# Finer first-layer waits, a reordered solo edge step, and a regrouped planning section

A Trainium2 kernel in raw Bass, reviewed for correctness before it was run.

## The reference

~~~python
import numpy as np
import jax
import jax.numpy as jnp
def _softmax(x, axis=-1):
    return jax.nn.softmax(x, axis=axis)
def _gelu(x):
    return jax.nn.gelu(x, approximate=True)
def _silu(x):
    return jax.nn.silu(x)
def _sigmoid(x):
    return jax.nn.sigmoid(x)
def _layernorm(x, axis=-1, eps=1e-05):
    m = jnp.mean(x, axis=axis, keepdims=True)
    v = jnp.var(x, axis=axis, keepdims=True)
    return (x - m) / jnp.sqrt(v + eps)
def _scatter_add(tgt, idx, src, axis=0):
    return tgt.at[idx].add(src)
def _segment_sum(src, seg, n):
    return jax.ops.segment_sum(src, seg, n)
kernel_name = 'mk_gnn_preln_d1_gnn_r32_904e82'
def setup_inputs(seed: int=0):
    np.random.seed(seed)
    _w = jnp.asarray
    def _rec_inputs():
        import jax
        import jax.numpy as jnp
        _gk = jax.random.key(seed)
        x = -0.000202 + 1 * jax.random.normal(jax.random.fold_in(_gk, 1), (50000, 128), jnp.float32)
        src = jax.random.randint(jax.random.fold_in(_gk, 2), (25000,), 0, 50000, jnp.int32)
        dst = jax.random.randint(jax.random.fold_in(_gk, 3), (25000,), 0, 50000, jnp.int32)
        _o = jnp.argsort(dst, stable=True)
        src = src[_o]
        dst = dst[_o]
        edge_attr_128 = -9.77346e-05 + 0.999888 * jax.random.normal(jax.random.fold_in(_gk, 12), (25000, 128), jnp.float32)
        return (x, src, dst, edge_attr_128)
    x, src, dst, edge_attr_128 = _rec_inputs()
    def _L0_gnn_setup():
        import jax, jax.numpy as jnp
        import numpy as np
        N, E = (50000, 12500)
        OBJ_D, REL_D, EFF_D, HID = (128, 128, 128, 256)
        def _mlp_params(key, in_d, hid, out_d, scale=0.02):
            k1, k2 = jax.random.split(key)
            return (jax.random.normal(k1, (in_d, hid), jnp.float32) * scale, jnp.zeros((hid,), jnp.float32), jax.random.normal(k2, (hid, out_d), jnp.float32) * scale, jnp.zeros((out_d,), jnp.float32))
        def _mlp(x, w1, b1, w2, b2):
            h = jax.nn.relu(x @ w1 + b1)
            return h @ w2 + b2
        key = jax.random.key(seed)
        ks = jax.random.split(key, 7)
        objects = jax.random.normal(ks[0], (N, OBJ_D), jnp.float32)
        relations = jax.random.normal(ks[1], (E, REL_D), jnp.float32)
        senders = jax.random.randint(ks[2], (E,), 0, N, jnp.int32)
        receivers = jax.random.randint(ks[3], (E,), 0, N, jnp.int32)
        re_w1, re_b1, re_w2, re_b2 = _mlp_params(ks[4], 2 * OBJ_D + REL_D, HID, EFF_D)
        oe_w1, oe_b1, oe_w2, oe_b2 = _mlp_params(ks[5], OBJ_D, HID, EFF_D)
        ea_w1, ea_b1, ea_w2, ea_b2 = _mlp_params(ks[6], EFF_D + OBJ_D, HID, OBJ_D)
        return dict(objects=objects, relations=relations, senders=senders, receivers=receivers, re_w1=re_w1, re_b1=re_b1, re_w2=re_w2, re_b2=re_b2, oe_w1=oe_w1, oe_b1=oe_b1, oe_w2=oe_w2, oe_b2=oe_b2, ea_w1=ea_w1, ea_b1=ea_b1, ea_w2=ea_w2, ea_b2=ea_b2)
    _L0_gnn_all = _L0_gnn_setup()
    _L0_gnn_in = {k: v for k, v in _L0_gnn_all.items() if k in ('re_w1', 're_b1', 're_w2', 're_b2', 'oe_w1', 'oe_b1', 'oe_w2', 'oe_b2', 'ea_w1', 'ea_b1', 'ea_w2', 'ea_b2')}
    del _L0_gnn_all
    return {'x': x, 'src': src, 'dst': dst, 'edge_attr_128': edge_attr_128, 'L0_gnn_re_w1': _L0_gnn_in['re_w1'], 'L0_gnn_re_b1': _L0_gnn_in['re_b1'], 'L0_gnn_re_w2': _L0_gnn_in['re_w2'], 'L0_gnn_re_b2': _L0_gnn_in['re_b2'], 'L0_gnn_oe_w1': _L0_gnn_in['oe_w1'], 'L0_gnn_oe_b1': _L0_gnn_in['oe_b1'], 'L0_gnn_oe_w2': _L0_gnn_in['oe_w2'], 'L0_gnn_oe_b2': _L0_gnn_in['oe_b2'], 'L0_gnn_ea_w1': _L0_gnn_in['ea_w1'], 'L0_gnn_ea_b1': _L0_gnn_in['ea_b1'], 'L0_gnn_ea_w2': _L0_gnn_in['ea_w2'], 'L0_gnn_ea_b2': _L0_gnn_in['ea_b2']}
def reference(x, src, dst, edge_attr_128, L0_gnn_re_w1, L0_gnn_re_b1, L0_gnn_re_w2, L0_gnn_re_b2, L0_gnn_oe_w1, L0_gnn_oe_b1, L0_gnn_oe_w2, L0_gnn_oe_b2, L0_gnn_ea_w1, L0_gnn_ea_b1, L0_gnn_ea_w2, L0_gnn_ea_b2):
    import jax
    import jax.numpy as jnp
    def _L0_gnn_ref(objects, relations, senders, receivers, re_w1, re_b1, re_w2, re_b2, oe_w1, oe_b1, oe_w2, oe_b2, ea_w1, ea_b1, ea_w2, ea_b2):
        import jax, jax.numpy as jnp
        import numpy as np
        N, E = (50000, 12500)
        OBJ_D, REL_D, EFF_D, HID = (128, 128, 128, 256)
        def _mlp_params(key, in_d, hid, out_d, scale=0.02):
            k1, k2 = jax.random.split(key)
            return (jax.random.normal(k1, (in_d, hid), jnp.float32) * scale, jnp.zeros((hid,), jnp.float32), jax.random.normal(k2, (hid, out_d), jnp.float32) * scale, jnp.zeros((out_d,), jnp.float32))
        def _mlp(x, w1, b1, w2, b2):
            h = jax.nn.relu(x @ w1 + b1)
            return h @ w2 + b2
        _obj_enc = _mlp(objects, oe_w1, oe_b1, oe_w2, oe_b2)
        rel_inputs = jnp.concatenate([objects[senders], objects[receivers], relations], axis=-1)
        rel_effects = _mlp(rel_inputs, re_w1, re_b1, re_w2, re_b2)
        agg_effects = jax.ops.segment_sum(rel_effects, receivers, num_segments=objects.shape[0])
        effect_inputs = jnp.concatenate([objects, agg_effects], axis=-1)
        updated_objects = _mlp(effect_inputs, ea_w1, ea_b1, ea_w2, ea_b2)
        return updated_objects
    h = jnp.maximum(_layernorm(x, axis=-1), 0.0)
    x = x + _L0_gnn_ref(h, edge_attr_128, src, dst, L0_gnn_re_w1, L0_gnn_re_b1, L0_gnn_re_w2, L0_gnn_re_b2, L0_gnn_oe_w1, L0_gnn_oe_b1, L0_gnn_oe_w2, L0_gnn_oe_b2, L0_gnn_ea_w1, L0_gnn_ea_b1, L0_gnn_ea_w2, L0_gnn_ea_b2)
    return x
_drawn_inputs = setup_inputs
def setup_inputs(seed=0):
    import zlib
    import numpy as np
    out = dict(_drawn_inputs(seed))
    spreads = {'L0_gnn_re_b1': (0.0, 0.8),
     'L0_gnn_re_b2': (0.0, 2.0),
     'L0_gnn_oe_b1': (0.0, 0.1),
     'L0_gnn_oe_b2': (0.0, 0.1),
     'L0_gnn_ea_b1': (0.0, 0.404),
     'L0_gnn_ea_b2': (0.0, 0.1)}
    factors = {'edge_attr_128': 8.0, 'L0_gnn_re_w1': 8.0, 'L0_gnn_re_w2': 8.0}
    for name, (base, spread) in spreads.items():
        noise = np.random.default_rng([zlib.crc32(name.encode()), seed]).standard_normal(out[name].shape)
        drawn = base * np.exp(spread * noise) if base else spread * noise
        out[name] = jnp.asarray(drawn.astype(out[name].dtype))
    for name, factor in factors.items():
        out[name] = (out[name] * factor).astype(out[name].dtype)
    return out
~~~

## The kernel before

This version passed the check below.

Parts that the change does not touch are left out, as marked.

~~~python
import concourse.bass as bass
from concourse import mybir
from contextlib import ExitStack
P = 128
F32 = mybir.dt.float32
F32R = mybir.dt.float32r
I32 = mybir.dt.int32
ALU = mybir.AluOpType
ACT = mybir.ActivationFunctionType
AX = mybir.AxisListType
def gnn_program(nc, x, src, dst, ea, re_w1, re_b1, re_w2, re_b2, ea_w1, ea_b1, ea_w2, ea_b2, out):
    N, D = x.shape
    E = src.shape[0]
    HID = re_w1.shape[1]
    C = HID // P
    T = 4
    G = T * P
    EG = E // G
    EDGE_TAIL = E - G
    DONE = (EG * G - EDGE_TAIL) // T
    NP = N // (2 * G)
    NODE_TAIL = N - 2 * G
    SPARE = N
    EPS = 1e-5
    LOADS = 16 * (3 + C)
    LAG = 3
    FIRST = 4
    MOST = EG - 4
    STRIP = 2 * G
    STRIPS = EG - 1 - FIRST
    LOW = N - STRIPS * STRIP
    LOW_PARTS = 2
    PARTS = 24
    SHIFT = STRIP.bit_length() - 1
    assert (EG * G - EDGE_TAIL) % T == 0 and D == P and EG * G < E and NP * 2 * G < N and NP == EG
    assert FIRST > LAG and STRIP == 1 << SHIFT and LOW % LOW_PARTS == 0
    agg = nc.dram_tensor("agg", [N + P, D], F32, kind="Internal").ap()
    ctx = ExitStack()
    with ctx:
        def sb(name, shape, dt=F32):
            return ctx.enter_context(nc.sbuf_tensor(name, shape, dt))
        def ps(name, shape):
            return ctx.enter_context(nc.psum_tensor(name, shape, F32))
        def sem(name):
            return ctx.enter_context(nc.semaphore(name))
        w1 = [sb("w1e", [P, 3, HID]), sb("w1n", [P, 2, HID])]
        w1hi = [sb("w1e_hi", [P, 3, HID], F32R), sb("w1n_hi", [P, 2, HID], F32R)]
        w1lo = [sb("w1e_lo", [P, 3, HID], F32R), sb("w1n_lo", [P, 2, HID], F32R)]
        w2 = [sb("w2e", [P, C, D]), sb("w2n", [P, C, D])]
        b1 = [sb("b1e", [P, C]), sb("b1n", [P, C])]
# ... lines 51 to 56 left out
        ZQ = 1024
        zeros = sb("zeros", [P, ZQ])
        dst_rows = sb("dst_rows", [EG + 1, G], I32)
        least = sb("least", [EG + 1, 1], I32)
        least_pair = sb("least_pair", [EG + 1, 1], I32)
        group_no = sb("group_no", [EG + 1, 1])
        most = sb("most", [EG + 1, 3], I32)
        most_strip = sb("most_strip", [EG + 1, 1], I32)
        ahead = sb("ahead", [EG + 1, 1])
        need = sb("need", [EG + 1, 3])
        plan = sb("plan", [1, 8])
        waits = sb("waits", [1, EG + 1])
        WAITS = 7
        ctrl = sb("ctrl", [1, WAITS + EG + 1], I32)
        src_all = sb("src_all", [P, EG + 1, T], I32)
        dst_all = sb("dst_all", [P, EG + 1, T], I32)
        gidx = [sb(f"gidx{b}", [P, 2, T], I32) for b in range(2)]
        sidx_new = sb("sidx_new", [P, T], I32)
        sidx = sb("sidx", [P, T], I32)
        gath = [sb(f"gath{b}", [P, 2, T, D]) for b in range(2)]
        ea_in = [sb(f"ea_in{b}", [P, T, D]) for b in range(2)]
        dst_bc = sb("dst_bc", [P, 2, G], I32)
        dstf = sb("dstf", [P, EG + 1, T])
        off = sb("off", [P, EG + 1, T])
        same = sb("same", [P, T, P], F32R)
        masked = sb("masked", [P, T, P])
        repeats = sb("repeats", [P, T])
        off2 = sb("off2", [P, T])
        rel = sb("rel", [P, T, D])
        rel_parts = sb("rel_parts", [P, T, 2, D], F32R)
        losum = sb("losum", [P, T, D])
        relsum_new = sb("relsum_new", [P, T, D])
        relsum = [sb(f"relsum{b}", [P, T, D]) for b in range(2)]
        tiles = [2 * T, T, T]
        parts = [3, 2, 2]
        h = [sb(f"h{r}", [P, tiles[r], D]) for r in range(3)]
        st = [sb(f"st{r}", [P, tiles[r], 6]) for r in range(3)]
        mv = [sb(f"mv{r}", [P, tiles[r], 2]) for r in range(3)]
        sd = [sb(f"sd{r}", [P, tiles[r]]) for r in range(3)]
        rs = [sb(f"rs{r}", [P, tiles[r]]) for r in range(3)]
        shift = [None] + [sb(f"shift{r}", [P, T]) for r in (1, 2)]
        hi = [sb(f"hi{r}", [P, parts[r], G], F32R) for r in range(3)]
        lo = [sb(f"lo{r}", [P, parts[r], G], F32R) for r in range(3)]
        hid = [sb(f"hid{r}", [P, C, G]) for r in range(3)]
        xin = [None] + [sb(f"xin{r}", [P, T, D]) for r in (1, 2)]
        xb = [None] + [sb(f"xb{r}", [P, T, D]) for r in (1, 2)]
        agg_in = [None] + [sb(f"agg_in{r}", [P, T, D]) for r in (1, 2)]
        res = [None] + [sb(f"res{r}", [P, T, D]) for r in (1, 2)]
        tps = [ps(f"tps{b}", [P, G]) for b in range(3)]
        l1ps = [ps(f"l1ps{c}", [P, G]) for c in range(C)]
        l2ps = ps("l2ps", [P, G])
        sumps = [ps(f"sumps{b}", [P, G]) for b in range(2)]
        loaded = [sem("loaded_e"), sem("loaded_n")]
        first_idx = sem("first_idx")
# ... lines 111 to 118 left out
        split = [sem("split_e"), sem("split_n")]
        planning = sem("planning")
        need_set = sem("need_set")
        need_turned = sem("need_turned")
        ctrl_set = sem("ctrl_set")
        gidx_set = sem("gidx_set")
        gathered = [[sem(f"gathered{b}_{k}") for k in range(T)] for b in range(2)]
# ... lines 126 to 146 left out
        inverse = [sem(f"inverse{r}") for r in range(3)]
        shift_set = [None] + [sem(f"shift_set{r}") for r in (1, 2)]
        normed = [sem(f"normed{r}") for r in range(3)]
        transposed = [sem(f"transposed{r}") for r in range(3)]
        hi_set = [sem(f"hi_set{r}") for r in range(3)]
        lo_set = [sem(f"lo_set{r}") for r in range(3)]
        x_loaded = [None] + [sem(f"x_loaded{r}") for r in (1, 2)]
        xb_set = [None] + [sem(f"xb_set{r}") for r in (1, 2)]
        agg_loaded = [None] + [sem(f"agg_loaded{r}") for r in (1, 2)]
        agg_used = [None] + [sem(f"agg_used{r}") for r in (1, 2)]
        stored = [None] + [sem(f"stored{r}") for r in (1, 2)]
        l1_done = sem("l1_done")
        hid_set = sem("hid_set")
# ... lines 160 to 165 left out
        def tiled(t):
            return t[:, :].rearrange("p (k f) -> p k f", k=T)
        def half(b, part):
            return sumps[b][:, :].rearrange("p (k h f) -> p k h f", k=2, h=2)[:, :, part, :]
        def wait(eng, s, value):
            if not isinstance(value, int) or value > 0:
                eng.wait_ge(s, value)
        def read_plan(eng):
            eng.wait_ge(ctrl_set, 1)
            lead = FIRST + eng.value_load(ctrl[0:1, 0:1], min_val=0, max_val=EG + 1 - FIRST)
            bound = FIRST + eng.value_load(ctrl[0:1, 1:2], min_val=0, max_val=EG - 1 - FIRST)
            alone = 1 + eng.value_load(ctrl[0:1, 2:3], min_val=0, max_val=EG - FIRST)
            joint = eng.value_load(ctrl[0:1, 3:4], min_val=0, max_val=EG - 1 - FIRST)
            return eng.snap(lead), eng.snap(bound), eng.snap(alone), joint
        def nothing(*_):
            pass
        def run(eng, edge_step, enter, step, enter_pairs, pair_step):
            for e in range(FIRST):
                edge_step(e)
            lead, bound, alone, joint = read_plan(eng)
            with eng.If(lead > FIRST):
                with eng.Fori(FIRST, bound) as e:
                    edge_step(e)
            with eng.If(lead < EG + 1):
# ... lines 190 to 222 left out
        def _(sp):
# ... lines 224 to 261 left out
            load_weights(0, re_w1, re_b1, re_w2, re_b2)
            sp.dma_start(dst_rows[0:EG, :], dst[0:EG * G].rearrange("(g n) -> g n", n=G)).then_inc(rows_loaded, 16)
            sp.dma_start(dst_rows[EG:EG + 1, :], dst[EDGE_TAIL:E].unsqueeze(0)).then_inc(rows_loaded, 16)
            sp.wait_ge(gathered[0][T - 2], 32)
            for side, t in ((src, src_all), (dst, dst_all)):
# ... lines 267 to 276 left out
            load_ea(2, 2 * G)
            sp.wait_ge(ctrl_set, 1)
            in_strips = sp.value_load(ctrl[0:1, 4:5], min_val=0, max_val=1)
            zeroed_end = sp.value_load(ctrl[0:1, 5:6], min_val=1, max_val=16 * STRIPS + 1)
# ... lines 281 to 285 left out
            def zero_strip(e):
                with sp.If(in_strips > 0):
                    sp.wait_ge(zeroed, 16 * (e - FIRST) + 1)
                    zero(LOW + (e - FIRST) * STRIP, STRIP, zeroed)
            def edge_step(e):
# ... lines 291 to 323 left out
        def _(pool):
# ... lines 325 to 329 left out
            nc.gpsimd.iota(spare[:, :], pattern=[[0, 1]], base=SPARE, channel_multiplier=1,
                           allow_small_or_imprecise_dtypes=True).then_inc(consts, 1)
            nc.gpsimd.iota(group_no[:, :], pattern=[[0, 1]], base=0, channel_multiplier=1,
                           allow_small_or_imprecise_dtypes=True).then_inc(consts, 1)
            pool.wait_ge(consts, 5)
            nc.gpsimd.affine_select(out=ident[:, :], in_=ident[:, :], compare_op=ALU.not_equal, fill=1.0,
# ... lines 336 to 347 left out
            def gather(e, k):
                b, n = slot(e)
                prior = before(e)
                if not isinstance(e, int) or prior >= 0:
                    pool.wait_ge(normed[0], T * prior + k + 1)
                pool.sem_inc(pool_passed, 1)
                for s in range(2):
                    nc.gpsimd.indirect_dma_start(
                        gath[b][:, s, k, :], None, x,
                        bass.IndirectOffsetOnAxis(ap=gidx[b][:, s, k:k + 1], axis=0)).then_inc(gathered[b][k], 16)
            def scatter(e, k):
                if k == 0:
# ... lines 360 to 364 left out
                    pool.wait_ge(sidx_kept, e + 1)
                    if isinstance(e, int) and e == 0:
                        pool.wait_ge(ctrl_set, 1)
                        pool.wait_ge(low_zeroed, 16 * (LOW_PARTS + 1))
                        pool.wait_ge(all_zeroed, pool.value_load(ctrl[0:1, 6:7], min_val=1, max_val=16 * PARTS + 1))
                    pool.sem_inc(pool_passed, 1)
                    strips_needed = pool.value_load(ctrl[0:1, bass.ds(WAITS + e, 1)], min_val=1, max_val=16 * STRIPS + 1)
                    pool.wait_ge(zeroed, strips_needed)
                wait(pool, scattered, 16 * (T * e + k))
                pool.sem_inc(pool_passed, 1)
                nc.gpsimd.indirect_dma_start(
                    agg, bass.IndirectOffsetOnAxis(ap=sidx[:, k:k + 1], axis=0),
                    relsum[sum_buffer(e)][:, k, :], None, compute_op=ALU.add).then_inc(scattered, 16)
            def keep_x(r, j, before):
                pool.wait_ge(x_loaded[r], 16 * (j + 1))
                pool.wait_ge(results, before)
                nc.gpsimd.tensor_tensor(xb[r][:, :, :], xin[r][:, :, :],
                                        b2n[:, :].unsqueeze(1).to_broadcast([P, T, D]), ALU.add).then_inc(xb_set[r], 1)
            copy_gidx(0)
            for k in range(T):
# ... lines 385 to 388 left out
            pool.wait_ge(idx_loaded, 64)
            def edge_step(e, joint=False):
                more = not isinstance(e, int) or e + 2 <= EG
                mixed = joint or early(e)
                if more and mixed:
                    copy_gidx(e + 2)
                for k in range(T):
                    if not isinstance(e, int) or e > 0:
                        scatter(e - 1, k)
                    if more and mixed:
                        gather(e + 2, k)
                if more and not mixed:
                    copy_gidx(e + 2)
                    for k in range(T):
                        gather(e + 2, k)
            def step(e, j, kind):
                pool.wait_ge(loaded[1], LOADS)
                keep_x(1, j, e + 2 * j - 1)
                keep_x(2, j, e + 2 * j)
                edge_step(e, joint=True)
            def keep_pair(j):
                keep_x(1, j, turn_alone(j) - 1)
# ... lines 411 to 421 left out
        def _(pe):
            def transpose_edges(e):
                b, n = slot(e)
                pe.wait_ge(ea_loaded[b], 16 * n)
                for k in range(T):
                    last = nc.tensor.transpose(tps[2][:, k * P:(k + 1) * P], ea_in[b][:, k, :], ident[:, :])
                last.then_inc(ea_used, 1)
                for k in range(T):
                    pe.wait_ge(normed[0], T * e + k + 1)
                    for s in range(2):
                        last = nc.tensor.transpose(tps[s][:, k * P:(k + 1) * P], h[0][:, s * T + k, :], ident[:, :])
                last.then_inc(transposed[0], 1)
            def transpose_nodes(r, j):
                pe.wait_ge(agg_loaded[r], 16 * (j + 1))
                for k in range(T):
                    last = nc.tensor.transpose(tps[1][:, k * P:(k + 1) * P], agg_in[r][:, k, :], ident[:, :])
                last.then_inc(agg_used[r], 1)
                pe.wait_ge(normed[r], T * (j + 1))
                for k in range(T):
                    last = nc.tensor.transpose(tps[0][:, k * P:(k + 1) * P], h[r][:, k, :], ident[:, :])
                last.then_inc(transposed[r], 1)
            def layer1(r, n, turn, c):
                K = parts[r]
                w = min(r, 1)
                wait(pe, hid_set, C * (turn - 1) + c + 1 if not isinstance(turn, int) or turn > 0 else 0)
                if c == 0:
                    pe.wait_ge(hi_set[r], K * (n + 1))
                for q in range(K):
                    for part, first in ((w1hi[w], True), (w1lo[w], False)):
                        nc.tensor.matmul(l1ps[c][:, :], part[:, q, c * P:(c + 1) * P], hi[r][:, q, :],
                                         start=(q == 0 and first), stop=False)
                if c == 0:
                    pe.wait_ge(lo_set[r], n + 1)
                for q in range(K):
                    last = nc.tensor.matmul(l1ps[c][:, :], w1hi[w][:, q, c * P:(c + 1) * P], lo[r][:, q, :],
                                            start=False, stop=(q == K - 1))
                last.then_inc(l1_done, 1)
            def layer2(r, turn):
                pe.wait_ge(hid_set, C * (turn + 1))
                wait(pe, results, turn)
                w = w2[min(r, 1)]
                for k in range(T):
                    for c in range(C):
                        last = nc.tensor.matmul(l2ps[:, k * P:(k + 1) * P], hid[r][:, c, k * P:(k + 1) * P],
                                                w[:, c, :], start=(c == 0), stop=(c == C - 1))
                last.then_inc(l2_done, 1)
            def sum_same(e):
                pe.wait_ge(rello_set, e + 1)
                pe.wait_ge(same_set, e + 1)
                wait(pe, relnew_set, e)
                for k in range(T):
                    last = nc.tensor.matmul(sumps[k // 2][:, k % 2 * 2 * D:(k % 2 + 1) * 2 * D], same[:, k, :],
                                            rel_parts[:, k, :, :], start=True, stop=True)
                last.then_inc(summed, 1)
            def edge_step(e):
                layer1(0, e, e, 0)
                if not isinstance(e, int) or e > 0:
                    sum_same(e - 1)
                layer1(0, e, e, 1)
                layer2(0, e)
                if not isinstance(e, int) or e < EG:
                    transpose_edges(e + 1)
            def step(e, j, kind):
# ... lines 485 to 501 left out
            def pair_step(j, kind):
# ... lines 503 to 511 left out
                layer2(2, turn + 1)
            pe.wait_ge(consts, 7)
            pe.wait_ge(need_set, 1)
            for n in range(3):
                last = nc.tensor.transpose(sumps[0][0:1, n * P:n * P + EG + 1], need[:, n:n + 1], ident[0:EG + 1, 0:EG + 1])
            last.then_inc(need_turned, 1)
            transpose_edges(0)
            pe.wait_ge(loaded[0], LOADS)
            pe.wait_ge(split[0], 1)
            def enter(lead, edges):
                pe.wait_ge(split[1], 1)
                sum_same(lead - 1)
            run(pe, edge_step, enter, step, enter_pairs, pair_step)
        @block.scalar
        def _(act):
# ... lines 527 to 529 left out
            def high_edges(e):
                act.wait_ge(ea_used, e + 1)
                nc.scalar.activation(hi[0][:, 2, :], tps[2][:, :], ACT.Copy).then_inc(hi_set[0], 1)
                act.wait_ge(transposed[0], e + 1)
                for q in range(2):
                    nc.scalar.activation(hi[0][:, q, :], tps[q][:, :], ACT.Relu).then_inc(hi_set[0], 1)
            def high_nodes(r, j):
                act.wait_ge(agg_used[r], j + 1)
                nc.scalar.activation(hi[r][:, 1, :], tps[1][:, :], ACT.Copy).then_inc(hi_set[r], 1)
                act.wait_ge(transposed[r], j + 1)
                nc.scalar.activation(hi[r][:, 0, :], tps[0][:, :], ACT.Relu).then_inc(hi_set[r], 1)
            def hidden(r, turn, c, before):
                act.wait_ge(l1_done, C * turn + c + 1)
                if c == 0:
                    wait(act, l2_done, before)
                b = b1[min(r, 1)]
                nc.scalar.activation(hid[r][:, c, :], l1ps[c][:, :], ACT.Relu, bias=b[:, c:c + 1]).then_inc(hid_set, 1)
            def normalise(r, j):
# ... lines 548 to 556 left out
            def low_sums(e):
                act.wait_ge(summed, e + 1)
                wait(act, relnew_set, e)
                for b in range(2):
                    last = nc.scalar.activation(losum[:, 2 * b:2 * b + 2, :], half(b, 1), ACT.Copy)
                last.then_inc(losum_set, 1)
            def sums(e):
                act.wait_ge(relnew_set, e + 1)
                wait(act, scattered, 16 * T * (max(e - 1, 0) if early(e) else e))
                nc.scalar.activation(relsum[sum_buffer(e)][:, :, :], relsum_new[:, :, :], ACT.Copy).then_inc(relsum_set, 1)
            act.wait_ge(consts, 7)
            deviations(0, 0)
            high_edges(0)
            act.wait_ge(loaded[0], LOADS)
            def edge_step(e):
                more = not isinstance(e, int) or e < EG
                hidden(0, e, 0, e)
                if not isinstance(e, int) or e > 0:
                    low_sums(e - 1)
                    sums(e - 1)
                hidden(0, e, 1, e)
                if more:
                    deviations(0, e + 1)
                    high_edges(e + 1)
                high_rel(e, e)
                if isinstance(e, int) and e == FIRST - 1:
                    for r in (1, 2):
                        deviations(r, 0)
                    normalise(1, 0)
            def enter(lead, edges):
                act.wait_ge(loaded[1], LOADS)
                low_sums(lead - 1)
                sums(lead - 1)
            def step(e, j, kind):
                turn = e + 2 * j
                hidden(0, turn, 0, turn)
                high_nodes(1, j)
                normalise(2, j)
                if kind < 2:
                    deviations(0, e + 1)
                hidden(0, turn, 1, turn)
                hidden(1, turn + 1, 0, turn)
# ... lines 599 to 608 left out
                normalise(1, j + 1)
                sums(e)
            def enter_pairs(j):
                high_nodes(1, j)
# ... lines 613 to 629 left out
        def _(dve):
            def statistics(r, n):
                for t in range(tiles[r]):
                    if r == 0 and t % 2 == 0:
                        b, count = slot(n)
                        dve.wait_ge(gathered[b][t // 2], 32 * count)
                    if r and t == 0:
                        dve.wait_ge(x_loaded[r], 16 * (n + 1))
                    last = nc.vector.bn_stats(st[r][:, t, :], source(r, n, t))
# ... lines 639 to 650 left out
            def normalise_edges(e):
                dve.wait_ge(inverse[0], e + 1)
                for t in range(2 * T):
                    last = nc.vector.tensor_scalar(h[0][:, (t % 2) * T + t // 2, :], source(0, e, t), mv[0][:, t, 0:1],
                                                   rs[0][:, t:t + 1], ALU.subtract, ALU.mult)
                    if t % 2:
                        last.then_inc(normed[0], 1)
            def shifts(r, j):
                dve.wait_ge(inverse[r], j + 1)
                nc.vector.scalar_tensor_tensor(out=shift[r][:, :], in0=mv[r][:, :, 0], scalar=-1.0, in1=rs[r][:, :],
                                               op0=ALU.mult, op1=ALU.mult).then_inc(shift_set[r], 1)
            def mark_same(e, tail=False):
                b, n = slot(e)
                dve.wait_ge(bc_loaded[b], 16 * n)
                if tail:
                    nc.vector.memset(dst_bc[:, b, 0:DONE * T], -1).then_inc(tail_cut, 1)
                    dve.wait_ge(tail_cut, 1)
                wait(dve, summed, e)
                nc.vector.tensor_tensor(same[:, :, :], dst_bc[:, b, :].rearrange("p (q k) -> p k q", k=T),
                                        dstf[:, e, :].unsqueeze(2).to_broadcast([P, T, P]), ALU.is_equal).then_inc(same_set, 1)
            def rows_to_add(e):
                dve.wait_ge(same_set, e + 1)
                for k in range(T):
                    last = nc.vector.tensor_tensor_reduce(masked[:, k, :], same[:, k, :], earlier[:, :], 1.0, 0.0,
                                                          ALU.mult, ALU.add, repeats[:, k:k + 1])
                last.then_inc(repeats_set, 1)
                dve.wait_ge(repeats_set, e + 1)
                nc.vector.scalar_tensor_tensor(out=off2[:, :], in0=repeats[:, :], scalar=0.5, in1=off[:, e, :],
                                               op0=ALU.is_ge, op1=ALU.mult).then_inc(off2_set, 1)
                dve.wait_ge(off2_set, e + 1)
                wait(dve, sidx_kept, e)
                nc.vector.tensor_tensor(sidx_new[:, :], off2[:, :], dstf[:, e, :], ALU.add).then_inc(sidx_set, 1)
            def low_edges(e):
                for n, q in enumerate((2, 0, 1)):
                    dve.wait_ge(hi_set[0], 3 * e + n + 1)
                    if q == 2:
                        nc.vector.tensor_tensor(lo[0][:, q, :], tps[q][:, :], hi[0][:, q, :].bitcast(F32), ALU.subtract)
                    else:
                        last = nc.vector.scalar_tensor_tensor(out=lo[0][:, q, :], in0=tps[q][:, :], scalar=0.0,
                                                              in1=hi[0][:, q, :].bitcast(F32), op0=ALU.max, op1=ALU.subtract)
                last.then_inc(lo_set[0], 1)
            def low_nodes(r, j):
                dve.wait_ge(hi_set[r], 2 * j + 1)
                nc.vector.tensor_tensor(lo[r][:, 1, :], tps[1][:, :], hi[r][:, 1, :].bitcast(F32), ALU.subtract)
                dve.wait_ge(hi_set[r], 2 * j + 2)
                nc.vector.scalar_tensor_tensor(out=lo[r][:, 0, :], in0=tps[0][:, :], scalar=0.0,
                                               in1=hi[r][:, 0, :].bitcast(F32), op0=ALU.max, op1=ALU.subtract).then_inc(lo_set[r], 1)
            def edge_results(e, turn):
                dve.wait_ge(l2_done, turn + 1)
                wait(dve, relhi_set, e)
                wait(dve, rello_set, e)
                nc.vector.tensor_tensor(rel[:, :, :], tiled(l2ps),
                                        b2e[:, :].unsqueeze(1).to_broadcast([P, T, D]), ALU.add).then_inc(results, 1)
            def low_rel(e):
                dve.wait_ge(relhi_set, e + 1)
                wait(dve, summed, e)
                nc.vector.tensor_tensor(rel_parts[:, :, 1, :], rel[:, :, :], rel_parts[:, :, 0, :].bitcast(F32),
                                        ALU.subtract).then_inc(rello_set, 1)
            def add_parts(e):
                dve.wait_ge(losum_set, e + 1)
                wait(dve, relsum_set, e)
                for b in range(2):
                    last = nc.vector.tensor_tensor(relsum_new[:, 2 * b:2 * b + 2, :], half(b, 0),
                                                   losum[:, 2 * b:2 * b + 2, :], ALU.add)
                last.then_inc(relnew_set, 1)
            def node_results(r, j, turn):
                dve.wait_ge(l2_done, turn + 1)
                dve.wait_ge(xb_set[r], j + 1)
                wait(dve, stored[r], 16 * j)
                nc.vector.tensor_tensor(res[r][:, :, :], tiled(l2ps), xb[r][:, :, :], ALU.add).then_inc(results, 1)
            steps = [0]
            def planned(ins):
                steps[0] += 1
                ins.then_inc(planning, 1)
                dve.wait_ge(planning, steps[0])
            nc.vector.memset(zeros[:, :], 0.0).then_inc(zeros_set, 1)
            dve.wait_ge(consts, 7)
            dve.wait_ge(rows_loaded, 32)
            planned(nc.vector.tensor_reduce(out=least[:, :], in_=dst_rows[:, :], axis=AX.X, op=ALU.min))
            planned(nc.vector.tensor_scalar(least_pair[:, :], least[:, :], (2 * G).bit_length() - 1, None, ALU.arith_shift_right))
            planned(nc.vector.tensor_tensor(need[:, 0:1], group_no[:, :], least_pair[:, :], ALU.subtract))
            planned(nc.vector.tensor_reduce(out=most[:, 0:1], in_=dst_rows[:, :], axis=AX.X, op=ALU.max))
            planned(nc.vector.tensor_scalar(most[:, 1:2], most[:, 0:1], float(STRIP - LOW), 0.0, ALU.add, ALU.max))
            planned(nc.vector.tensor_scalar(most_strip[:, :], most[:, 1:2], SHIFT, None, ALU.arith_shift_right))
            planned(nc.vector.tensor_copy(need[:, 1:2], most_strip[:, :]))
            planned(nc.vector.tensor_scalar(ahead[:, :], group_no[:, :], float(1 - FIRST), 0.0, ALU.add, ALU.max))
            nc.vector.tensor_tensor(need[:, 2:3], need[:, 1:2], ahead[:, :], ALU.subtract).then_inc(need_set, 1)
            def split_weights(n):
                dve.wait_ge(loaded[n], LOADS)
                nc.vector.tensor_copy(w1hi[n][:, :, :], w1[n][:, :, :]).then_inc(whi_set, 1)
                dve.wait_ge(whi_set, n + 1)
                nc.vector.tensor_tensor(w1lo[n][:, :, :], w1[n][:, :, :], w1hi[n][:, :, :].bitcast(F32),
                                        ALU.subtract).then_inc(split[n], 1)
            split_weights(0)
            statistics(0, 0)
            combine(0, 0)
            invert(0, 0)
            normalise_edges(0)
            low_edges(0)
            dve.wait_ge(need_turned, 1)
            planned(nc.vector.tensor_reduce(out=plan[:, 0:1], in_=sumps[0][0:1, 0:EG + 1], axis=AX.X, op=ALU.max))
            planned(nc.vector.tensor_scalar(plan[:, 1:2], plan[:, 0:1], float(LAG), float(FIRST), ALU.add, ALU.max))
            planned(nc.vector.tensor_scalar(plan[:, 2:3], plan[:, 1:2], float(MOST), float(EG + 1), ALU.is_gt, ALU.mult))
            planned(nc.vector.tensor_tensor(plan[:, 3:4], plan[:, 1:2], plan[:, 2:3], ALU.max))
            planned(nc.vector.tensor_scalar(plan[:, 3:4], plan[:, 3:4], float(EG + 1), None, ALU.min))
            planned(nc.vector.tensor_scalar(plan[:, 4:5], plan[:, 3:4], float(EG - 1), None, ALU.min))
            planned(nc.vector.tensor_scalar(ctrl[:, 0:1], plan[:, 3:4], float(-FIRST), None, ALU.add))
            planned(nc.vector.tensor_scalar(ctrl[:, 1:2], plan[:, 4:5], float(-FIRST), None, ALU.add))
            planned(nc.vector.tensor_scalar(plan[:, 5:6], plan[:, 3:4], -1.0, float(EG), ALU.mult, ALU.add))
            planned(nc.vector.tensor_scalar(ctrl[:, 2:3], plan[:, 5:6], 0.0, None, ALU.max))
            planned(nc.vector.tensor_scalar(ctrl[:, 3:4], plan[:, 5:6], -1.0, 0.0, ALU.add, ALU.max))
            planned(nc.vector.tensor_reduce(out=plan[:, 6:7], in_=sumps[0][0:1, 2 * P:2 * P + EG + 1], axis=AX.X, op=ALU.max))
            planned(nc.vector.tensor_scalar(plan[:, 7:8], plan[:, 6:7], 0.0, None, ALU.is_le))
            planned(nc.vector.tensor_copy(ctrl[:, 4:5], plan[:, 7:8]))
            planned(nc.vector.tensor_scalar(ctrl[:, 5:6], plan[:, 7:8], 16.0 * STRIPS, 1.0, ALU.mult, ALU.add))
            planned(nc.vector.tensor_scalar(ctrl[:, 6:7], plan[:, 7:8], -16.0 * PARTS, 16.0 * PARTS + 1, ALU.mult, ALU.add))
            planned(nc.vector.tensor_scalar(waits[:, :], sumps[0][0:1, P:P + EG + 1], plan[:, 7:8], 16.0, ALU.mult, ALU.mult))
            nc.vector.tensor_scalar(ctrl[:, WAITS:WAITS + EG + 1], waits[:, :], 1.0, None, ALU.add).then_inc(ctrl_set, 1)
            dve.wait_ge(idx_loaded, 64)
            nc.vector.tensor_copy(dstf[:, :, :], dst_all[:, :, :]).then_inc(dstf_cast, 1)
            dve.wait_ge(dstf_cast, 1)
            nc.vector.tensor_copy(dstf[0:DONE, EG, :], spare[0:DONE, 0:1].to_broadcast([DONE, T])).then_inc(dstf_cast, 1)
            dve.wait_ge(dstf_cast, 2)
            nc.vector.tensor_scalar(off[:, :, :], dstf[:, :, :], -1.0, spare[:, 0:1], ALU.mult, ALU.add).then_inc(dstf_set, 1)
            dve.wait_ge(dstf_set, 1)
            def is_int(e, n):
                return isinstance(e, int) and e == n
            def node_statistics(j):
                for r in (1, 2):
                    statistics(r, j)
                for r in (1, 2):
                    combine(r, j)
            def node_inverses(j):
                for r in (1, 2):
                    invert(r, j)
                for r in (1, 2):
                    shifts(r, j)
            def edge_step(e):
                more = not is_int(e, EG)
                if not is_int(e, 0):
                    add_parts(e - 1)
                mark_same(e, is_int(e, EG))
                rows_to_add(e)
                if more:
                    statistics(0, e + 1)
                    combine(0, e + 1)
                    invert(0, e + 1)
                    normalise_edges(e + 1)
                edge_results(e, e)
                if more:
                    low_edges(e + 1)
                low_rel(e)
                if is_int(e, 0):
                    split_weights(1)
                if is_int(e, FIRST - 1):
                    node_statistics(0)
                    node_inverses(0)
            def step(e, j, kind):
                turn = e + 2 * j
                more = kind < 2
                if more:
                    statistics(0, e + 1)
                    combine(0, e + 1)
                low_nodes(1, j)
                if more:
                    invert(0, e + 1)
                    normalise_edges(e + 1)
                mark_same(e, kind == 2)
                low_nodes(2, j)
                edge_results(e, turn)
                rows_to_add(e)
                low_rel(e)
                node_results(1, j, turn + 1)
                node_statistics(j + 1)
                add_parts(e)
                node_inverses(j + 1)
                if more:
                    low_edges(e + 1)
                node_results(2, j, turn + 2)
# ... lines 830 to 841 left out
            def enter(lead, edges):
                add_parts(lead - 1)
            run(dve, edge_step, enter, step, enter_pairs, pair_step)
_INS = ["x", "src", "dst", "edge_attr_128", "L0_gnn_re_w1", "L0_gnn_re_b1", "L0_gnn_re_w2", "L0_gnn_re_b2",
        "L0_gnn_ea_w1", "L0_gnn_ea_b1", "L0_gnn_ea_w2", "L0_gnn_ea_b2"]
def kernel(**inputs):
    import numpy as np
    import concourse.bacc as bacc
    from concourse.bass_utils import run_bass_kernel_spmd
    nc = bacc.Bacc("TRN2", target_bir_lowering=False, num_devices=1)
    arrays, args = {}, []
    for name in _INS:
        a = np.ascontiguousarray(inputs[name])
        arrays[f"in_{name}"] = a
        args.append(nc.dram_tensor(f"in_{name}", a.shape, mybir.dt.from_np(a.dtype), kind="ExternalInput").ap())
    out = nc.dram_tensor("out", arrays["in_x"].shape, F32, kind="ExternalOutput").ap()
# ... lines 858 to 861 left out
~~~

## The change

The change shortens the kernel's start-up and its steps that run edges alone. The tensor engine starts each first-layer product as soon as the first high part is ready, taking the parts in the order in which the scalar engine makes them. The vector engine normalises the next edge group earlier in a step, and the scalar engine's copy of the row sums moves behind the next group's deviations to match. The planning arithmetic is grouped into stages of independent instructions with one wait per stage, and the control words are now ready before `low_edges(0)`.

~~~diff
--- before.py
+++ after.py
@@ -88,8 +88,9 @@
         relsum_new = sb("relsum_new", [P, T, D])
         relsum = [sb(f"relsum{b}", [P, T, D]) for b in range(2)]
         tiles = [2 * T, T, T]
         parts = [3, 2, 2]
+        order = [(2, 0, 1), (1, 0), (1, 0)]
         h = [sb(f"h{r}", [P, tiles[r], D]) for r in range(3)]
         st = [sb(f"st{r}", [P, tiles[r], 6]) for r in range(3)]
         mv = [sb(f"mv{r}", [P, tiles[r], 2]) for r in range(3)]
         sd = [sb(f"sd{r}", [P, tiles[r]]) for r in range(3)]
@@ -443,14 +444,14 @@
             def layer1(r, n, turn, c):
                 K = parts[r]
                 w = min(r, 1)
                 wait(pe, hid_set, C * (turn - 1) + c + 1 if not isinstance(turn, int) or turn > 0 else 0)
-                if c == 0:
-                    pe.wait_ge(hi_set[r], K * (n + 1))
-                for q in range(K):
-                    for part, first in ((w1hi[w], True), (w1lo[w], False)):
+                for i, q in enumerate(order[r]):
+                    if c == 0:
+                        pe.wait_ge(hi_set[r], K * n + i + 1)
+                    for part in (w1hi[w], w1lo[w]):
                         nc.tensor.matmul(l1ps[c][:, :], part[:, q, c * P:(c + 1) * P], hi[r][:, q, :],
-                                         start=(q == 0 and first), stop=False)
+                                         start=(i == 0 and part is w1hi[w]), stop=False)
                 if c == 0:
                     pe.wait_ge(lo_set[r], n + 1)
                 for q in range(K):
                     last = nc.tensor.matmul(l1ps[c][:, :], w1hi[w][:, q, c * P:(c + 1) * P], lo[r][:, q, :],
@@ -572,12 +573,14 @@
                 more = not isinstance(e, int) or e < EG
                 hidden(0, e, 0, e)
                 if not isinstance(e, int) or e > 0:
                     low_sums(e - 1)
-                    sums(e - 1)
                 hidden(0, e, 1, e)
                 if more:
                     deviations(0, e + 1)
+                if not isinstance(e, int) or e > 0:
+                    sums(e - 1)
+                if more:
                     high_edges(e + 1)
                 high_rel(e, e)
                 if isinstance(e, int) and e == FIRST - 1:
                     for r in (1, 2):
@@ -680,9 +683,9 @@
                 dve.wait_ge(off2_set, e + 1)
                 wait(dve, sidx_kept, e)
                 nc.vector.tensor_tensor(sidx_new[:, :], off2[:, :], dstf[:, e, :], ALU.add).then_inc(sidx_set, 1)
             def low_edges(e):
-                for n, q in enumerate((2, 0, 1)):
+                for n, q in enumerate(order[0]):
                     dve.wait_ge(hi_set[0], 3 * e + n + 1)
                     if q == 2:
                         nc.vector.tensor_tensor(lo[0][:, q, :], tps[q][:, :], hi[0][:, q, :].bitcast(F32), ALU.subtract)
                     else:
@@ -717,25 +720,25 @@
                 dve.wait_ge(l2_done, turn + 1)
                 dve.wait_ge(xb_set[r], j + 1)
                 wait(dve, stored[r], 16 * j)
                 nc.vector.tensor_tensor(res[r][:, :, :], tiled(l2ps), xb[r][:, :, :], ALU.add).then_inc(results, 1)
-            steps = [0]
-            def planned(ins):
-                steps[0] += 1
+            stages = [0]
+            def end_stage(ins):
+                stages[0] += 1
                 ins.then_inc(planning, 1)
-                dve.wait_ge(planning, steps[0])
+                dve.wait_ge(planning, stages[0])
             nc.vector.memset(zeros[:, :], 0.0).then_inc(zeros_set, 1)
             dve.wait_ge(consts, 7)
             dve.wait_ge(rows_loaded, 32)
-            planned(nc.vector.tensor_reduce(out=least[:, :], in_=dst_rows[:, :], axis=AX.X, op=ALU.min))
-            planned(nc.vector.tensor_scalar(least_pair[:, :], least[:, :], (2 * G).bit_length() - 1, None, ALU.arith_shift_right))
-            planned(nc.vector.tensor_tensor(need[:, 0:1], group_no[:, :], least_pair[:, :], ALU.subtract))
-            planned(nc.vector.tensor_reduce(out=most[:, 0:1], in_=dst_rows[:, :], axis=AX.X, op=ALU.max))
-            planned(nc.vector.tensor_scalar(most[:, 1:2], most[:, 0:1], float(STRIP - LOW), 0.0, ALU.add, ALU.max))
-            planned(nc.vector.tensor_scalar(most_strip[:, :], most[:, 1:2], SHIFT, None, ALU.arith_shift_right))
-            planned(nc.vector.tensor_copy(need[:, 1:2], most_strip[:, :]))
-            planned(nc.vector.tensor_scalar(ahead[:, :], group_no[:, :], float(1 - FIRST), 0.0, ALU.add, ALU.max))
-            nc.vector.tensor_tensor(need[:, 2:3], need[:, 1:2], ahead[:, :], ALU.subtract).then_inc(need_set, 1)
+            nc.vector.tensor_scalar(ahead[:, :], group_no[:, :], float(1 - FIRST), 0.0, ALU.add, ALU.max)
+            nc.vector.tensor_reduce(out=least[:, :], in_=dst_rows[:, :], axis=AX.X, op=ALU.min)
+            end_stage(nc.vector.tensor_reduce(out=most[:, 0:1], in_=dst_rows[:, :], axis=AX.X, op=ALU.max))
+            nc.vector.tensor_scalar(least_pair[:, :], least[:, :], SHIFT, None, ALU.arith_shift_right)
+            end_stage(nc.vector.tensor_scalar(most[:, 1:2], most[:, 0:1], float(STRIP - LOW), 0.0, ALU.add, ALU.max))
+            nc.vector.tensor_tensor(need[:, 0:1], group_no[:, :], least_pair[:, :], ALU.subtract)
+            end_stage(nc.vector.tensor_scalar(most_strip[:, :], most[:, 1:2], SHIFT, None, ALU.arith_shift_right))
+            nc.vector.tensor_copy(need[:, 1:2], most_strip[:, :])
+            nc.vector.tensor_tensor(need[:, 2:3], most_strip[:, :], ahead[:, :], ALU.subtract).then_inc(need_set, 1)
             def split_weights(n):
                 dve.wait_ge(loaded[n], LOADS)
                 nc.vector.tensor_copy(w1hi[n][:, :, :], w1[n][:, :, :]).then_inc(whi_set, 1)
                 dve.wait_ge(whi_set, n + 1)
@@ -745,28 +748,26 @@
             statistics(0, 0)
             combine(0, 0)
             invert(0, 0)
             normalise_edges(0)
+            dve.wait_ge(need_turned, 1)
+            nc.vector.tensor_reduce(out=plan[:, 0:1], in_=sumps[0][0:1, 0:EG + 1], axis=AX.X, op=ALU.max)
+            end_stage(nc.vector.tensor_reduce(out=plan[:, 1:2], in_=sumps[0][0:1, 2 * P:2 * P + EG + 1], axis=AX.X, op=ALU.max))
+            nc.vector.tensor_scalar(plan[:, 2:3], plan[:, 0:1], float(LAG), float(FIRST), ALU.add, ALU.max)
+            end_stage(nc.vector.tensor_scalar(plan[:, 3:4], plan[:, 1:2], 0.0, None, ALU.is_le))
+            nc.vector.tensor_scalar(plan[:, 4:5], plan[:, 2:3], float(MOST), float(EG + 1), ALU.is_gt, ALU.mult)
+            nc.vector.tensor_copy(ctrl[:, 4:5], plan[:, 3:4])
+            nc.vector.tensor_scalar(ctrl[:, 5:6], plan[:, 3:4], 16.0 * STRIPS, 1.0, ALU.mult, ALU.add)
+            nc.vector.tensor_scalar(ctrl[:, 6:7], plan[:, 3:4], -16.0 * PARTS, 16.0 * PARTS + 1, ALU.mult, ALU.add)
+            end_stage(nc.vector.tensor_scalar(waits[:, :], sumps[0][0:1, P:P + EG + 1], plan[:, 3:4], 16.0, ALU.mult, ALU.mult))
+            nc.vector.tensor_scalar(ctrl[:, WAITS:WAITS + EG + 1], waits[:, :], 1.0, None, ALU.add)
+            end_stage(nc.vector.tensor_scalar(plan[:, 5:6], plan[:, 2:3], plan[:, 4:5], float(EG + 1), ALU.max, ALU.min))
+            nc.vector.tensor_scalar(ctrl[:, 0:1], plan[:, 5:6], float(-FIRST), None, ALU.add)
+            nc.vector.tensor_scalar(ctrl[:, 1:2], plan[:, 5:6], float(EG - 1), float(-FIRST), ALU.min, ALU.add)
+            end_stage(nc.vector.tensor_scalar(plan[:, 6:7], plan[:, 5:6], -1.0, float(EG), ALU.mult, ALU.add))
+            nc.vector.tensor_scalar(ctrl[:, 2:3], plan[:, 6:7], 0.0, None, ALU.max)
+            nc.vector.tensor_scalar(ctrl[:, 3:4], plan[:, 6:7], -1.0, 0.0, ALU.add, ALU.max).then_inc(ctrl_set, 1)
             low_edges(0)
-            dve.wait_ge(need_turned, 1)
-            planned(nc.vector.tensor_reduce(out=plan[:, 0:1], in_=sumps[0][0:1, 0:EG + 1], axis=AX.X, op=ALU.max))
-            planned(nc.vector.tensor_scalar(plan[:, 1:2], plan[:, 0:1], float(LAG), float(FIRST), ALU.add, ALU.max))
-            planned(nc.vector.tensor_scalar(plan[:, 2:3], plan[:, 1:2], float(MOST), float(EG + 1), ALU.is_gt, ALU.mult))
-            planned(nc.vector.tensor_tensor(plan[:, 3:4], plan[:, 1:2], plan[:, 2:3], ALU.max))
-            planned(nc.vector.tensor_scalar(plan[:, 3:4], plan[:, 3:4], float(EG + 1), None, ALU.min))
-            planned(nc.vector.tensor_scalar(plan[:, 4:5], plan[:, 3:4], float(EG - 1), None, ALU.min))
-            planned(nc.vector.tensor_scalar(ctrl[:, 0:1], plan[:, 3:4], float(-FIRST), None, ALU.add))
-            planned(nc.vector.tensor_scalar(ctrl[:, 1:2], plan[:, 4:5], float(-FIRST), None, ALU.add))
-            planned(nc.vector.tensor_scalar(plan[:, 5:6], plan[:, 3:4], -1.0, float(EG), ALU.mult, ALU.add))
-            planned(nc.vector.tensor_scalar(ctrl[:, 2:3], plan[:, 5:6], 0.0, None, ALU.max))
-            planned(nc.vector.tensor_scalar(ctrl[:, 3:4], plan[:, 5:6], -1.0, 0.0, ALU.add, ALU.max))
-            planned(nc.vector.tensor_reduce(out=plan[:, 6:7], in_=sumps[0][0:1, 2 * P:2 * P + EG + 1], axis=AX.X, op=ALU.max))
-            planned(nc.vector.tensor_scalar(plan[:, 7:8], plan[:, 6:7], 0.0, None, ALU.is_le))
-            planned(nc.vector.tensor_copy(ctrl[:, 4:5], plan[:, 7:8]))
-            planned(nc.vector.tensor_scalar(ctrl[:, 5:6], plan[:, 7:8], 16.0 * STRIPS, 1.0, ALU.mult, ALU.add))
-            planned(nc.vector.tensor_scalar(ctrl[:, 6:7], plan[:, 7:8], -16.0 * PARTS, 16.0 * PARTS + 1, ALU.mult, ALU.add))
-            planned(nc.vector.tensor_scalar(waits[:, :], sumps[0][0:1, P:P + EG + 1], plan[:, 7:8], 16.0, ALU.mult, ALU.mult))
-            nc.vector.tensor_scalar(ctrl[:, WAITS:WAITS + EG + 1], waits[:, :], 1.0, None, ALU.add).then_inc(ctrl_set, 1)
             dve.wait_ge(idx_loaded, 64)
             nc.vector.tensor_copy(dstf[:, :, :], dst_all[:, :, :]).then_inc(dstf_cast, 1)
             dve.wait_ge(dstf_cast, 1)
             nc.vector.tensor_copy(dstf[0:DONE, EG, :], spare[0:DONE, 0:1].to_broadcast([DONE, T])).then_inc(dstf_cast, 1)
@@ -786,22 +787,23 @@
                 for r in (1, 2):
                     shifts(r, j)
             def edge_step(e):
                 more = not is_int(e, EG)
-                if not is_int(e, 0):
-                    add_parts(e - 1)
-                mark_same(e, is_int(e, EG))
-                rows_to_add(e)
                 if more:
                     statistics(0, e + 1)
                     combine(0, e + 1)
+                if not is_int(e, 0):
+                    add_parts(e - 1)
+                if more:
                     invert(0, e + 1)
                     normalise_edges(e + 1)
+                mark_same(e, is_int(e, EG))
+                rows_to_add(e)
                 edge_results(e, e)
                 if more:
                     low_edges(e + 1)
                 low_rel(e)
-                if is_int(e, 0):
+                if is_int(e, FIRST - 2):
                     split_weights(1)
                 if is_int(e, FIRST - 1):
                     node_statistics(0)
                     node_inverses(0)
~~~

## The check

The check is the build for the chip, then a run in the instruction-level simulator with its race detector on. The run must end, and the outputs must be finite and agree with the reference within bounds. The ways it can end:

A. it passes
B. a data race: two accesses to the same memory (SBUF, PSUM or DRAM) that nothing orders, a PSUM bank conflict among them
C. a semaphore race: a wait that different increments can meet, or an increment or clear that is not ordered with a wait and can change what the wait sees
D. deadlock or hang: instructions wait on each other for ever, whether the build finds the cycle, the simulator stops, or the run times out
E. NaN or inf turns up in an output or on the way
F. wrong values: finite, but they differ from the reference by more than the check allows
G. a read of memory that was never written or still holds another tile's data, or an access out of bounds
H. the build refuses the kernel: no space, an operand or instruction that the hardware rules do not allow, or a check of the builder such as low-precision accumulation
I. the chip stops the program with an error

## The review, before the run

With these shapes T=4, G=512, EG=48, STRIP=1024, SHIFT=10 and FIRST=4. `dst` is sorted, so group g starts near row 1024g and the plan should give lead=4. The run then takes `edge_step(0..3)`, `enter` and the joint steps; the solo `Fori` is built but probably skipped.

**Step reorder: deadlock (least trusted).**
- DVE now runs statistics/combine(e+1), add_parts(e-1), invert/normalise(e+1), mark_same(e), rows_to_add(e).
- ACT now runs low_sums(e-1), hidden 1, deviations(e+1), sums(e-1), high_edges(e+1).
- `sums(e-1)` newly sits behind combine(e+1), so gathered(e+1) must not need it. Pool issues gather(e+1) in its step e-1, beside scatter(e-2), which depends on sums(e-2) one ACT step earlier.
- add_parts(e-1) needs low_sums(e-1), then sum_same(e-1). That takes rello_set e and same_set e, both from DVE step e-1.
- invert(e+1) needs deviations(e+1), which ACT now runs before waiting on relnew_set.
- rows_to_add(e) waits `sidx_kept` e, from scatter(e-1, 0), which may need sums(e-1). That needs only combine and add_parts, both earlier in the DVE step.
- Step 1: gathered(2) comes from Pool step 0 with no scatter. Step 2: gathered(3) follows scatter(0), fed by sums(0) in ACT step 1. No cycle.

**Step reorder: buffers.**
- `h[0]`: normalise(e+1) overwrites what PE transposed for e. low_edges(e), in the previous DVE step or the preamble, waited on `hi_set`, which follows `transposed[0]`.
- `mv`, `sd`, `rs`: combine(e+1) follows normalise(e), which passed inverse(e) and so deviations(e). ACT rewrites `sd` only after combine(e+1).
- `same` keeps its `summed` wait. `relsum_new` keeps relsum_set e in `add_parts`. `sumps` keeps relnew_set in `sum_same`, and `losum_set` separates the ACT and DVE reads of those banks.
- `dst_bc` is reloaded by SP code that is not shown. Its refill must follow `same_set`, which now fires later in the step.

**First layer.**
- ACT fills edge parts 2, 0, 1 and node parts 1, 0, exactly `order`. The waits 3n+1..3n+3 or 2n+1..2n+2 end at the old full count. ACT alone makes these increments, and `low_edges` already waits on intermediate values.
- `start=(i == 0 and part is w1hi[w])` is true once per bank and `stop` stays on the last low product. `l1ps[c]` is still protected by `hid_set`; c=1 follows c=0's full wait.
- ACT overwrites `hi[0]` only after hidden 1 saw l1_done 2e+2.

**Planning.**
- Stage ends: `most` 0 covers `ahead` and `least`; `most` 1 covers `least_pair`; `most_strip` precedes both last `need` columns. No instruction reads a result of its own stage.
- After the transpose, plan 0/1, then 2/3, then 4 with `waits`, then 5, then 6 are each separated by a wait. `ctrl` 0–6 and every wait word are written before `ctrl_set`.
- One increment on the last of several DVE instructions is the proven pattern of `rows_to_add` and `add_parts`.
- `(2 * G).bit_length() - 1` equals SHIFT=10. max then min in one instruction gives the old lead; min(plan5, 47)-4 gives the old bound.
- `most_strip` int32 minus `ahead` fp32 mixes dtypes as `group_no` minus `least_pair` already did.
- `need_turned` needs only `consts` and `need_set` on PE, so waiting before `low_edges(0)` is safe. PE next writes `sumps` only after same_set and rello_set 1.

**Other.** `split_weights(1)` at e=2 still precedes `enter`, where PE waits `split[1]`. Pointer-plus-immediate scalars were already in use. Changed summation order is only fp32 rounding. No bank or tile is added.

What remains is an ordering in SP or Pool lines that are not shown.

Chances: A 0.88, B 0.04, C 0.01, D 0.03, E 0.005, F 0.015, G 0.005, H 0.01, I 0.005.

Forecast: A.

## The result

The version passed the check.

## Which parts matter

Each of these was run through the same check:

- the change without its part at lines 447 to 576 (from `if c == 0:`) of the kernel before: failed with a data race ("RaceCondition: Single-core race (core 0) / WRITE(relsum1) without proper synchronization with prior op WRITE(relsum1) which is Activation instruction #15, but this WRITE is only synchronized with Activation instructions through #14. / Prior Instruction I-3514 : ACT Activation wait:S[relnew_set]>=1 out=[dt.float32@relsum1_set:[[512, 128], [1, 512]]] in=[dt.float32@relsum_new_set:[[512, 128], [1, 512]], 0, 1, 0] func=ActivationFunctionType.Copy  update:S[relsum_set]++1")

## Why

The passing run covers the whole change. The one partial run leaves out the first-layer hunk together with the deletion of the old `sums(e - 1)`, and its failure is read below as bearing on the latter. The rest is argued from the code.

**The move of `sums(e - 1)`, with the run.** Counting from the hunk headers, line 447 is `if c == 0:` in `layer1`. Line 576 is the deleted `sums(e - 1)` in the scalar engine's `edge_step`. The insertion after `deviations(0, e + 1)` lies past line 579. So the reduced version apparently keeps both calls, and each solo step from e=1 copies the row sums twice.

The message fits. The prior write waits `S[relnew_set]>=1`, which is `sums(0)` in `edge_step(1)`. The second copy in that step repeats the same wait. For e=0 the `scattered` value is 0, so `wait` emits nothing. That shared wait reaches back through `add_parts(0)` to `low_sums(0)`, not to the first copy. The printed text does not name the second writer, so this remains a reading.

In the full change each group is copied once. The waits on `relnew_set` and `scattered` moved with the copy.

**Deadlock in the solo step.**
- Scalar order: `low_sums(e - 1)`, `hidden(0, e, 1, e)`, `deviations(0, e + 1)`, `sums(e - 1)`.
- Vector order: `combine(0, e + 1)`, `add_parts(e - 1)`, `invert(0, e + 1)`, `rows_to_add(e)`.

`sums(e - 1)` waits for `add_parts(e - 1)`. Before that, the vector engine needs the gathers of e+1 and `low_sums(e - 1)`. Pool issued those gathers in its step e-1, beside scatters of group e-2. The bodies of `invert` and `deviations` are left out; `invert` is taken to wait on `deviations`, which the scalar engine has already passed.

A slip would be `add_parts` after `invert` while `sums` stays before `deviations`. The scalar engine would sit at `sums`. The vector engine would sit at `invert`, waiting for a later scalar instruction, with `add_parts` behind it (not run).

**First-layer accumulation.** The scalar engine makes edge parts in the order 2, 0, 1 and node parts in the order 1, 0, which is `order`. The waits `K * n + i + 1` are 3n+1 to 3n+3 for edges and 2n+1 to 2n+2 for nodes. They end at the old full count before c=1 runs without its own wait on `hi_set`.

`start=(i == 0 and part is w1hi[w])` follows the loop position. The old `q == 0` test under order 2, 0, 1 would restart the bank at the third product. The two products of part 2 would be lost (not run).

**`hi[0]` and `h[0]`.** `high_edges(e + 1)` follows `hidden(0, e, 1, e)`, which waits for `l1_done` 2e+2. `normalise_edges(e + 1)` follows `low_edges(e)`, which waited on `hi_set`. The last two of those three increments follow `transposed[0]`.

**Planning stages.** There are three `end_stage` waits before `need_set` and five after it. Every value that is read was written in an earlier stage. `plan[:, 4:5]` precedes the wait on `waits`, and `plan[:, 5:6]` reads it after that wait. Moving it one stage later would let the vector engine read its own unfinished write (not run). All control words precede the single `ctrl_set` increment.

**Not settled.** No run isolates the first-layer order, the planning stages or the vector reorder. The solo `Fori` beyond the first four steps may not execute with this data. The refill of `dst_bc` and the definitions of `early` and `sum_buffer` are in lines left out.

## On a chip

Each planning stage waits on its last vector instruction and takes the earlier ones as finished. The Trainium skill, "VectorE: DVE Perf Modes", reports stale same-engine reads on trn2 where no semaphore separates two consecutive operations, and its page "PSUM — Partial Sum Buffer" calls the vector queue strict FIFO. No chip run is shown that tests a wait covering several earlier instructions, nor one that takes the solo loop.

## The review in hindsight

The forecast was right. The step that decided it was the deadlock trace: "`sums(e-1)` newly sits behind combine(e+1), so gathered(e+1) must not need it", followed by Pool issuing that gather "in its step e-1, beside scatter(e-2)". It listed both engines' new orders before saying who waits for whom, and closed the `sidx_kept` wait in the same way. The check on the start flag, "true once per bank", and the stage-by-stage reading of `plan` closed two ways to fail.

The weaker place is `relsum`. The review covered `relsum_new` through relsum_set and never stated what orders one write of `relsum` against the next. That is the buffer on which the reduced version raced. Its safety rests on one copy per group and on the `scattered` wait inside `sums`, which are printed, and on `sum_buffer` and `early`, whose definitions are not. The doubt over the `dst_bc` refill was fairly marked as resting on lines not shown.

## What to carry to other kernels

When a call moves within a step, check that the deletion and the insertion both happen and that the call still runs once per trip. A repeated write whose wait does not reach back to the first write can be reported as a race even on one engine, which is how the failure of the run with a part left out is read here. When waits are merged so that one covers several instructions, list for each read the stage that wrote its value. The Trainium skill, "VectorE: DVE Perf Modes", says that program order alone does not make a same-engine read safe.
